# A change to a kernel

A Trainium2 kernel in Tile. Each change is traced through the code before it is run; then its result is given, and at the end why.

## The inputs

From the reference program:

~~~python
kernel_name = 'mk_adaln_d1_jaxref_r4_85f897'
~~~

The reference program's inputs, by name, type and shape:

~~~text
L0_attn_x: float32 [1, 2048, 1024]
L0_attn_Wq: float32 [1024, 1024]
L0_attn_Wk: float32 [1024, 256]
L0_attn_Wv: float32 [1024, 256]
L0_attn_Wo: float32 [1024, 1024]
L0_ffn_route_w: float32 [8, 1024]
L0_ffn_A: float32 [8, 16, 1024]
L0_ffn_Bw: float32 [8, 1024, 16]
L0_c: float32 [1, 1024]
L0_wmod: float32 [1024, 6144]
~~~

## The kernel

This version passes the check below. Parts that the changes do not touch are left out, as marked.

~~~python
import collections
import math
from contextlib import ExitStack
import concourse.bass as bass
import concourse.tile as tile
from concourse import mybir
from concourse.masks import make_identity
from concourse._compat import with_exitstack
F32 = mybir.dt.float32
BF16 = mybir.dt.bfloat16
AF = mybir.ActivationFunctionType
ALU = mybir.AluOpType
AX = mybir.AxisListType
PSUM = bass.MemoryType.PSUM
P = 128
T = 2048
D = 1024
NC = D // P
HD = 32
NG = 8
E, R = 8, 16
ER = E * R
QB = 512
NQB = T // QB
TB = 256
EPS = 1e-5
MASKED = -3.0e38
ROPE_BASE = 500000.0
NW = 5
# ... lines 30 to 39 stand in the diff
    "root": (0.0, "", (("act", 0.45),)),
    "step": (0.0, "", (("dve", 0.6),)),
    "apply": (0.0, "", (("act", 1.2),)),
    "mark": (0.0, "", ()),
    "flip": (0.45, "W", FLIP),
    "route": (0.95, "C", (("dve", 1.3),)),
    "flip_wh": (0.12, "W", (("act", 0.4),)),
# ... lines 47 to 49 left out
TAIL = (
    NORM + ("flip", "flip") + NORM + ("route", "flip", "flip", "flip_wh", "route", "low", "low_out")
    + ("flip_wh", "low", "low_out")
)
PRE = tuple(k for k in NORM for _ in range(2)) + ("mark",)
TO_ENGINE, TO_PE, BETWEEN = 0.25, 0.2, 0.15
class Plan:
    FIELDS = (
# ... lines 58 to 64 stand in the diff
ENGINE = {"dve": Plan.DVE, "act": Plan.ACT, "pool": Plan.POOL}
# ... lines 66 to 72 stand in the diff
    marks = [i for i, k in enumerate(trail) if k == "mark"] or [-1]
    used, freed = 0, 0
    at = []
    seen_marks = 0
    token = gates["taken"]
    tokens_for = {}
    if trail[: len(PRE)] == list(PRE):
        token += 2
        tokens_for[0] = token
    for p in parts:
# ... lines 83 to 85 left out
        if p.mark:
            wait = marks[seen_marks] + 1
            seen_marks += 1
        need.append(wait)
        at.append((used, freed, token))
        freed += p.frees
        if p.push[-len(PRE) :] == PRE or p.push[: len(PRE)] == PRE:
            token += 2
            tokens_for[len(trail) + (0 if p.push[: len(PRE)] == PRE else len(p.push) - len(PRE))] = token
        for k in p.push:
# ... lines 96 to 102 stand in the diff
        if form == "R":
            price = 0.225 if old != "R" else 0.03
        elif form == "C":
            price = 0.14 if old == "R" else 0.16 if old == "W" else 0.03
        else:
            price = 0.22 if old == "R" else 0.16 if old == "C" else 0.06
        s[FORM] = form
        at = s[PE] + price
        return ready if ready > at else at
    def use(s, engine, us, after):
# ... lines 113 to 123 left out
    def divide(s):
        s[LATER] -= 1
        if s[LATER]:
            done = use(s, DVE, 0.83, s[RD] + BETWEEN)
        else:
            s[DIVIDED] = use(s, POOL, 1.27, s[DVE] + 0.09 + BETWEEN)
        s[PATH] = ("V", s[PATH])
    def maxima(s):
        n, t, kc = ahead[s[MAXIMA]]
# ... lines 133 to 139 stand in the diff
            if kc == qb and not on_pe:
# ... lines 141 to 147 stand in the diff
        n = s[ROWS]
        s[PE] = start(s, "C", max(s[T0], s[MINUS][n])) + 0.3
        s[WORK] += 0.3
        done = use(s, ACT, 0.5, s[PE] + TO_ENGINE)
        read(s, done)
        s[MINUS] = s[MINUS][:n] + (done + TO_PE,) + s[MINUS][n + 1 :]
        s[ROWS] += 1
    def scores(s):
        n, kc = tiles[s[SCORED]]
        if kc == 0:
            s[NOW] = n
            flush(s)
        width = QB - max(0, kc * P - steps[n][0] * QB)
        s[PE] = start(s, "R", max(s[T0], s[T1], s[MINUS][n] - 0.00167 * width)) + 0.00209 * width
        s[WORK] += 0.00209 * width
        if kc >= 4 * steps[n][0]:
            s[PE] += 0.13
        free, s[ETS] = s[ETS][0], s[ETS][1:]
        after = max(s[PE] + TO_ENGINE, free)
        for pr in range(2):
# ... lines 168 to 174 stand in the diff
    def sums(s):
        i = s[SUMMED]
        n, kc = tiles[i]
        nk = 4 * (steps[n][0] + 1)
        width = QB - max(0, kc * P - steps[n][0] * QB)
        ready = et_ready(s, i)
        s[PE] = start(s, "C", max(ready + TO_PE, s[SUM_BANK] if kc == 0 else 0.0)) + 0.00167 * width
        s[WORK] += 0.00167 * width
        if kc == nk - 1:
            s[SUM_BANK] = use(s, ACT, 0.5, s[PE] + TO_ENGINE) + TO_PE
        adder, us = (DVE, 0.0043) if n == last_step else (POOL, 0.00875)
# ... lines 186 to 192 left out
    def shares(s):
        flush(s)
        n = s[SHARED]
        ready = max(s[T0], s[ACC] + TO_PE, et_ready(s, ends[n] - 1) + TO_PE)
        s[PE] = start(s, "C", ready) + 0.00167 * (QB + 384)
        s[WORK] += 0.00167 * (QB + 384)
        s[ACC_FREE] = s[PE] + TO_ENGINE
        free_et(s, s[PE], 2)
        s[RD] = use(s, ACT, 0.5, s[PE] + TO_ENGINE)
        read(s, s[RD])
        s[LATER] = 5
        s[SHARED] += 1
    def other(s):
# ... lines 206 to 212 stand in the diff
            ready = max(ready, s[PART] + TO_PE)
        if p.divided:
            ready = max(ready, s[DIVIDED] + TO_PE)
        s[PE] = start(s, p.form, ready) + p.cost
        s[WORK] += p.cost
        s[CREDIT] -= p.cost
        for _ in range(p.frees):
            s[QUEUE] = max(s[QUEUE], s[PE] + 0.3) + 1.5
# ... lines 221 to 227 stand in the diff
        s[FILL] += 1
    def evict(s, who):
        done, after = 0.0, s[PE] + TO_ENGINE
        for e, us in who:
            if e == "pool":
                use(s, POOL, us, done + BETWEEN)
            else:
                done = max(done, use(s, ENGINE[e], us, after))
        return done
# ... lines 237 to 243 stand in the diff
            s[BANK] = done + TO_PE
            s[PART] = max(s[PART], done)
            if trail[s[TRAIL]] == "low_out":
                s[TOKENS] += 1
        else:
            for e, took in who:
                s[PART] = use(s, ENGINE[e], took, s[PART] + BETWEEN)
        s[TRAIL] += 1
        s[PATH] = ("T", s[PATH])
    def choices(s):
        found = []
        free2 = max(s[T0], s[T1])
# ... lines 256 to 265 stand in the diff
            n, kc = tiles[s[SCORED]]
            if n < s[ROWS] and s[SCORED] - s[SUMMED] < 2 and not (s[SHARED] < n and kc > 1):
# ... lines 268 to 279 stand in the diff
            found.append((max(s[BANK], s[PART] + TO_PE), "T", follow))
        i = s[FILL]
        if i < len(parts):
            p = parts[i]
            if (
                p.when <= s[NOW] and need[i] <= s[TRAIL] and at[i][2] <= s[TOKENS]
                and len(s[COME]) >= at[i][0]
                and (s[CREDIT] > -3.0 or behind or s[OPEN])
# ... lines 288 to 293 stand in the diff
        due.append(starts[n + 1] + span * (kc + LEAD) / (4 * (steps[n][0] + 1)))
    due.append(len(ahead))
    s = [0.0] * len(Plan.FIELDS)
    s[FORM], s[OPEN] = "C", False
    for f in (MAXIMA, SCORED, SUMMED, ROWS, SHARED, FILL, TRAIL, LATER):
        s[f] = 0
    s[KNOWN] = known
# ... lines 301 to 307 stand in the diff
    WIDTH, GRAIN = 120, 0.4
    PACE_OTHER, PACE_MAXIMA = 0.3, 1.0
    waiting = {0: [s]}
    key = 0
    top = 0
    best = None
    while key <= top:
        states = waiting.pop(key, ())
        key += 1
# ... lines 317 to 319 left out
        for s in states:
# ... lines 321 to 324 left out
            mark = (s[MAXIMA], s[SCORED], s[SUMMED], s[ROWS], s[SHARED], s[FILL], s[TRAIL], s[FORM])
            if mark not in kept or lost < kept[mark][0]:
                kept[mark] = (lost, s)
        for _, s in sorted(kept.values(), key=lambda k: k[0])[:WIDTH]:
# ... lines 329 to 342 left out
            if not found:
                if s[TRAIL] < s[KNOWN] and not KINDS[trail[s[TRAIL]]][0]:
# ... lines 345 to 347 left out
                    waiting.setdefault(k if k >= key else key, []).append(s)
# ... lines 349 to 352 left out
            for ready, letter, act in found:
# ... lines 354 to 362 left out
                waiting.setdefault(k, []).append(new)
                if k > top:
                    top = k
    order = []
    path = best[PATH]
    while path:
        order.append(path[0])
        path = path[1]
# ... lines 371 to 388 left out
):
    nc = tc.nc
    ctx.enter_context(tc.manual_schedule())
    const = ctx.enter_context(tc.tile_pool(name="const", bufs=1))
    wpool = ctx.enter_context(tc.tile_pool(name="wpool", bufs=NW))
    xpool = ctx.enter_context(tc.tile_pool(name="xpool", bufs=NX))
    qpool = ctx.enter_context(tc.tile_pool(name="qpool", bufs=12))
    one = ctx.enter_context(tc.tile_pool(name="one", bufs=1))
    two = ctx.enter_context(tc.tile_pool(name="two", bufs=2))
    tiny = ctx.enter_context(tc.tile_pool(name="tiny", bufs=4))
    epool = ctx.enter_context(tc.tile_pool(name="epool", bufs=4))
    ps_s = ctx.enter_context(tc.tile_pool(name="ps_s", bufs=3, space=PSUM))
    ps_o = ctx.enter_context(tc.tile_pool(name="ps_o", bufs=1, space=PSUM))
# ... lines 402 to 421 left out
    nc.gpsimd.affine_select(
        out=causal, in_=causal, pattern=[[0, 1], [-1, P]], compare_op=ALU.is_ge,
        fill=MASKED, base=0, channel_multiplier=1,
# ... lines 425 to 436 left out
    for j in range(4):
        rows = slice(j * HD, (j + 1) * HD)
        for table, op, fill in ((pick, ALU.is_equal, 0.0), (later, ALU.is_ge, MASKED)):
# ... lines 440 to 450 left out
    sign = const.tile([P, 1], F32, name="sign")
    rot_sb = two.tile([P, 512], F32, tag="half", name="rot_sb", bufs=3)[:, :P]
    nc.scalar.dma_start(rot_sb, rot)
    nc.vector.tensor_reduce(sign, rot_sb, AX.X, ALU.add)
    nc.vector.tensor_scalar_mul(sign, sign, -1.0)
    ar_sb = const.tile([P, NC, ER + E], F32, name="ar_sb")
    bw_sb = const.tile([P, D], F32, name="bw_sb")
    gate = const.tile([P, D], F32, name="gate")
    mod_cols = {i: const.tile([P, NC], F32, tag=f"mod{i}", name=f"mod{i}") for i in (0, 1, 3, 4)}
    k_t = const.tile([P, 2, T], F32, name="k_t")
    v_sb = const.tile([P, T // P, NG, HD], F32, name="v_sb")
    q_t = {}
    class Stream:
        def __init__(self, pool, tag, depth):
# ... lines 465 to 472 stand in the diff
                load(t)
                self.tiles.append(t)
        def take(self, n=1):
            got = self.tiles[self.used : self.used + n]
            assert len(got) == n
            self.used += n
            return got
        def loaded(self):
            return self.used < len(self.tiles)
        def free(self, n=1):
            self.freed += n
            self.pump()
    weights = Stream(wpool, "w", NW)
    tokens = Stream(xpool, "x", NX)
    def want_wmod(i, half):
        for kp in range(NC // 2):
            col = i * D + half * 512
            src = wmod[kp * 2 * P : (kp + 1) * 2 * P, col : col + 512].rearrange(
# ... lines 491 to 496 stand in the diff
                src = w[kq * 512 : (kq + 1) * 512, :].rearrange("(k p) n -> p k n", p=P)
                weights.loads.append(([P, 4, 256], lambda t, s=src: nc.sync.dma_start(t, s)))
        for half in range(2):
            for kp in range(4):
                src = wq[kp * 2 * P : (kp + 1) * 2 * P, half * 512 : (half + 1) * 512].rearrange(
                    "(k p) n -> p k n", p=P
                )
                weights.loads.append(([P, 2, 512], lambda t, s=src: nc.sync.dma_start(t, s)))
    wo_quads = wo.rearrange("(a j h d) n -> a h j d n", a=2, j=4, h=4, d=HD)
    def want_wo(pairs):
        for nh in range(2):
            for mp in pairs:
                def load(t, nh=nh, mp=mp):
                    for i in range(2):
                        m = 2 * mp + i
                        nc.sync.dma_start(
                            t[:, i, :], wo_quads[m // 4, m % 4][:, :, nh * 512 : (nh + 1) * 512]
                        )
                weights.loads.append(([P, 2, 512], load))
    def want_token(t):
# ... lines 517 to 526 stand in the diff
    def by_columns(dst, left, right, start, stop):
        for j in range(4):
            rows = slice(j * HD, (j + 1) * HD)
            nc.tensor.matmul(dst[rows], left[:, rows], right, start=start, stop=stop)
    now = [-1]
    steps = [(qb, m) for qb in range(NQB) for m in range(NG)]
    def norm_stats(xt, name):
        stats = tiny.tile([P, 2, 6], F32, tag="stats", name=f"stats_{name}")
        for h in range(2):
            nc.vector.bn_stats(stats[:, h, :], xt[:, h * 512 : (h + 1) * 512])
# ... lines 537 to 543 left out
        nc.scalar.activation(r0, r0, AF.Exp, scale=-0.5)
# ... lines 545 to 565 left out
        nc.scalar.activation(xn, xt, AF.Identity, bias=off, scale=rstd)
# ... lines 567 to 575 left out
    def feature_major(dst, xn, kh, scale, shift, name):
        ps = bank(f"tr_{name}")
        for j in range(4):
            k = kh * 4 + j
            nc.tensor.transpose(ps[:, j * P : (j + 1) * P], xn[:, k * P : (k + 1) * P], ident)
        for j in range(4):
            k = kh * 4 + j
            modulate(dst[:, k, :], ps[:, j * P : (j + 1) * P], scale, shift, k)
    trail = []
    pause = (0.0, True)
    class Modulation:
# ... lines 587 to 593 stand in the diff
                Part(0.9, "W", True, (("dve", slow),), frees=4),
            ]
        def want(self):
            want_wmod(self.i, self.half)
        def pre(self):
            return []
        def main(self, following):
            i, half = self.i, self.half
            parts = weights.take(4)
# ... lines 603 to 611 left out
            rows = two.tile([P, 512], F32, tag="half", bufs=3, name=f"rows_{i}_{half}")
# ... lines 613 to 616 left out
            if i in mod_cols:
# ... lines 618 to 622 left out
                dst = mod_cols[i][:, half * 4 : half * 4 + 4]
# ... lines 624 to 627 left out
            else:
                nc.tensor.matmul(ps, ones_p, rows, start=True, stop=True)
                cols = slice(half * 512, (half + 1) * 512)
                sgn = two.tile([P, 512], F32, tag="half", bufs=3, name=f"gsgn_{i}_{half}")
                nc.vector.tensor_scalar(sgn, ps, 0.0, 2.0, ALU.is_ge, ALU.mult)
                nc.vector.tensor_scalar_add(sgn, sgn, -1.0)
                dst = gate[:, cols] if i == 2 else rows
                nc.vector.tensor_mul(dst, ps, sgn)
                nc.vector.scalar_tensor_tensor(dst, dst, 0.25, sgn, ALU.max, ALU.mult)
# ... lines 637 to 668 stand in the diff
            b = self.b
            def source(s):
                if s == 0 and not hasattr(self, "xt"):
                    self.xt = tokens.take(2)
                return self.xt[s]
            def finished():
                self.ready = True
            first, second = (
                norm_actions(lambda s=s: source(s), lambda s=s: source(s), f"a_{b}_{s}")
                for s in range(2)
# ... lines 679 to 777 stand in the diff
                for t in self.tiles:
                    for i in range(count):
                        last, kinds = i == count - 1, ()
                        if last and nh == 1:
                            if t == self.tiles[-2]:
                                kinds += push
                            if self.pairs[-1] == 3 and t in self.tiles[1::2]:
                                kinds += TAIL
                        out.append(
                            Part(
                                0.86, "C", last,
                                (("dve", 0.65), ("pool", 1.3)) if last else (),
                                chunks=len(self.pairs) if t == self.tiles[0] and i == 0 else 0,
                                frees=int(t == self.tiles[-1] and i % 2 == 1), push=kinds,
                                divided=i == 0, when=self.when,
                                token=1 if nh == 0 and i == 0 and self.pairs[0] == 0 else 0,
                            )
                        )
            return out
# ... lines 797 to 801 left out
        def pre(self):
            return []
        def main(self, following):
            count = len(self.pairs)
            for nh in range(2):
                w = weights.take(count)
                cols = slice(nh * 512, (nh + 1) * 512)
                for t in self.tiles:
# ... lines 810 to 814 left out
                    rows = slice(t % 4 * P, (t % 4 + 1) * P)
                    for i in range(2 * count):
                        m = 2 * self.pairs[0] + i
                        last = i == 2 * count - 1
# ... lines 819 to 853 left out
        xt = x1[t]
        st = {}
        def flip(kh):
            feature_major(h2(), xn(), kh, mod_cols[4], mod_cols[3], f"c_{t}_{kh}")
# ... lines 858 to 869 left out
            first = tiny.tile([P, 1], F32, tag="first", name=f"first_{t}")
# ... lines 871 to 896 left out
    def finale(step):
        w = weights.take(2)
        last = q_t[3, 3]
        sums = {}
# ... lines 901 to 909 left out
            tmp = two.tile([P, 512], F32, tag="half", name=f"az_{t}_{nh}", bufs=3)
# ... lines 911 to 913 left out
            et = epool.tile([P, 4, QB], F32, tag="et", name=f"spare_{t}")
# ... lines 915 to 962 left out
        issue(2, 6)
        issue(3, 4, 5)
        issue(1, 8, 9)
        issue(2, 7)
        issue(3, 6)
        issue(2, 8, 9)
# ... lines 969 to 988 stand in the diff
    def worker():
# ... lines 990 to 996 stand in the diff
            while item.when > now[0]:
                yield None, True
            yield from item.main(following)
            done.add(n)
    work = worker()
# ... lines 1002 to 1023 stand in the diff
        return [
            ps_s.tile([P, 2, QB], F32, tag="sc", name=f"{name}_{pr}") for pr in range(2)
        ]
    groups = [(j, slice(j * HD, (j + 1) * HD)) for j in range(4)]
    maxima = {}
    def maxima_units(n):
        qb, m = steps[n]
        def unit(t, kc):
            nk = QB if kc < qb else (t + 1) * P
# ... lines 1033 to 1036 left out
            on_pe = kc == qb == 0
# ... lines 1038 to 1058 left out
        units = [lambda t=t, kc=kc: unit(t, kc) for t in range(4) for kc in range(qb + 1)]
        return units
    def split_maxima(n):
        qb, m = steps[n]
# ... lines 1063 to 1071 left out
        ps = ps_s.tile([P, 2, QB], F32, tag="sc", name=f"nt_{n}")[:, 0, :]
# ... lines 1073 to 1078 left out
    class Attend:
# ... lines 1080 to 1110 left out
            et = epool.tile([P, 4, QB], F32, tag="et", name=f"et_{self.n}_{kc}")
# ... lines 1112 to 1117 left out
        def weighted_sum(self, kc):
            off, et = self.offset(kc), self.ets[kc]
            if kc == 0:
                self.po = ps_o.tile([P, QB], F32, tag="po", name=f"po_{self.n}")
# ... lines 1122 to 1129 left out
        def accumulate(self, kc):
            off, et = self.offset(kc), self.ets[kc]
            if kc == 1:
                self.acc = one.tile([P, 4, QB], F32, tag="acc", name=f"acc_{self.n}")
                first = self.ets[0]
# ... lines 1135 to 1139 left out
        def denominators(self):
            pd = ps_s.tile([P, 2, QB], F32, tag="sc", name=f"pd_{self.n}")[:, 0, :]
            parts = [(0, self.acc)]
            parts += [(self.offset(kc), self.ets[kc]) for kc in (self.nk - 2, self.nk - 1)]
            for i, (off, et) in enumerate(parts):
                for j, rows in groups:
                    nc.tensor.matmul(
                        pd[rows, off:], ones_p[:, :HD], et[:, j, off:],
                        start=(i == 0), stop=(i == 2),
                    )
            self.rd = one.tile([P, QB], F32, tag="rd", name=f"rd_{self.n}")
            nc.scalar.copy(self.rd, pd)
        def invert(self, i):
            part = self.rd[:, i * P : (i + 1) * P]
            nc.vector.reciprocal(part, part)
# ... lines 1155 to 1168 stand in the diff
        ahead += [(n, t, kc) for t in range(4) for kc in range(qb + 1)]
# ... lines 1170 to 1186 stand in the diff
    rates, at = [], 0
    for qb in range(NQB):
        nk = 4 * (qb + 1)
# ... lines 1190 to 1199 stand in the diff
    for letter in order:
        if letter == "V":
            later_on.pop(0)()
            continue
        if letter == "T":
            trail.pop(0)[1]()
            continue
        i = done_of[letter]
        done_of[letter] += 1
# ... lines 1209 to 1215 stand in the diff
            now[0] = n
            attend[n].weights(kc)
        elif letter == "P":
            n, kc = tiles[i]
            attend[n].weighted_sum(kc)
            attend[n].accumulate(kc)
        elif letter == "D":
            step = attend[i]
            step.denominators()
# ... lines 1225 to 1231 left out
    dense[0] = True
    now[0] = len(steps)
    finale(attend[-1])
def kernel(**inputs):
# ... lines 1236 to 1244 left out
    rows = np.arange(P) % (HD // 2)
# ... lines 1246 to 1267 left out
    for name, v in named.items():
        v = np.ascontiguousarray(v)
        arrays[f"in_{name}_dram"] = v
        args.append(
            nc.dram_tensor(
# ... lines 1273 to 1275 left out
    args.append(nc.dram_tensor("out_0_dram", (T, D), F32, kind="ExternalOutput").ap())
# ... lines 1277 to 1280 left out
~~~

## The check

Each version is built for the chip and then run in the instruction-level simulator with its race detector on. The run must end, and the outputs must be finite and agree with the reference within bounds. A version can fail by a data race, a semaphore race, a deadlock, NaN or inf, wrong values, a read of memory that it has not written, or a refusal by the build. The simulator fills memory that was never written with NaN and refuses most reads of bytes that still belong to an earlier tile. Tile gives a tile its slot at its first write; tiles of one tag take their slots in the order in which the code first writes them, while other ready work may be reordered; a deadlock over slots is found when the kernel is built. The race detector takes semaphore waits and drains, with what follows from them, as order. Queue order serves between TensorE's matmuls and transposes, except in the row-tile case below; on another engine it does not order a compute instruction's write after an earlier compute instruction's read, whatever the distance. It also counts as data races, when nothing orders them, two engines on one PSUM bank and 32-partition quadrant, reads included; two matmuls from different row tiles of one tiling mode into one bank and quadrant; and two Pool instructions in which different Q7 cores both read or both write the same 16 partitions, the cores being counted from each operand's start partition. A wait on an engine's compute instruction covers its earlier compute instructions. Most reads of SBUF or PSUM bytes last written under another tensor's name are refused, padding included.

## Change 1, to the kernel above

~~~diff
--- before.py
+++ after.py
@@ -30,10 +30,12 @@
 NX = 4
 LEAD = 3
 Part = collections.namedtuple(
-    "Part", "cost form last evict chunks frees mark push divided when token",
-    defaults=((), 0, 0, False, (), False, -1, 0),
+    "Part", "cost form last evict chunks frees mark push divided when token pair",
+    defaults=((), 0, 0, False, (), False, -1, 0, False),
 )
 FLIP = (("act", 0.9), ("dve", 0.8))
+TURN = (("dve", 1.4), ("pool", 2.6))
+PAIRED = 4
 NORM = ("stats", "root", "step", "apply")
 KINDS = {
     "stats": (0.0, "", (("dve", 1.6),)),
@@ -58,7 +60,7 @@
         "pe", "dve", "act", "pool", "form", "t0", "t1", "t2", "bank", "open", "part", "credit",
         "maxima", "scored", "summed", "rows", "shared", "fill", "trail", "known", "later", "rd",
         "divided", "ets", "sum_bank", "acc", "acc_free", "minus", "ready", "come", "queue", "now",
-        "tokens", "path", "work",
+        "tokens", "turned", "bank2", "path", "work",
     )
 for _i, _f in enumerate(Plan.FIELDS):
     setattr(Plan, _f.upper(), _i)
@@ -66,7 +68,7 @@
 def plan_order(parts, trail, steps, ahead, starts, tiles, ends, rates, gates):
     (PE, DVE, ACT, POOL, FORM, T0, T1, T2, BANK, OPEN, PART, CREDIT, MAXIMA, SCORED, SUMMED, ROWS,
      SHARED, FILL, TRAIL, KNOWN, LATER, RD, DIVIDED, ETS, SUM_BANK, ACC, ACC_FREE, MINUS, READY,
-     COME, QUEUE, NOW, TOKENS, PATH, WORK) = range(len(Plan.FIELDS))
+     COME, QUEUE, NOW, TOKENS, TURNED, BANK2, PATH, WORK) = range(len(Plan.FIELDS))
     trail = list(trail)
     known = len(trail)
     need = []
@@ -96,7 +98,8 @@
             if k == "mark":
                 marks.append(len(trail))
             trail.append(k)
-    phase_ends = gates["ends"]
+    unit_needs = gates["units"]
+    sums_need = gates["sums"]
     last_step = len(steps) - 1
     def start(s, form, ready):
         old = s[FORM]
@@ -133,7 +136,10 @@
         qb = steps[n][0]
         nk = QB if kc < qb else (t + 1) * P
         on_pe = kc == qb == 0
-        s[PE] = start(s, "R", max(s[T0], s[T1])) + 0.00167 * nk + (0.4 if on_pe else 0.0)
+        ready, turned = max(s[T0], s[T1]), unit_needs[s[MAXIMA]][1]
+        if turned:
+            ready = max(ready, s[TURNED][turned - 1] + TO_PE)
+        s[PE] = start(s, "R", ready) + 0.00167 * nk + (0.4 if on_pe else 0.0)
         s[WORK] += 0.00167 * nk
         for pr in range(2):
             after = s[PE] + TO_ENGINE
@@ -141,7 +147,7 @@
                 after = use(s, DVE, 0.4, after)
             read(s, use(s, DVE, 0.07 + 0.00208 * nk, after))
         s[MAXIMA] += 1
-        if s[MAXIMA] == starts[n + 1]:
+        if s[MAXIMA] - 1 == final[n]:
             done = use(s, POOL, 1.3, use(s, DVE, 0.15, 0.0) + BETWEEN)
             s[MINUS] = s[MINUS] + (done + TO_PE,)
     def rows(s):
@@ -168,7 +174,7 @@
             done = use(s, ACT, 0.07 + 0.00166 * width, after)
             read(s, done)
         s[READY] = s[READY][1:] + (done,)
-        s[CREDIT] = min(s[CREDIT], 4.0) + rates[s[SCORED]]
+        s[CREDIT] += rates[s[SCORED]]
         s[SCORED] += 1
     def et_ready(s, i):
         return s[READY][i - s[SCORED] + 4]
@@ -206,7 +212,7 @@
         i = s[FILL]
         p = parts[i]
         used, freed, _ = at[i]
-        ready = 0.0 if s[OPEN] else s[BANK]
+        ready = 0.0 if s[OPEN] else s[BANK2] if p.pair else max(s[BANK], s[BANK2])
         if p.chunks:
             ready = max(ready, s[COME][used - 1])
         if p.mark:
@@ -221,7 +227,11 @@
             s[COME] = s[COME] + (s[QUEUE] + 2.5,)
         s[OPEN] = not p.last
         if p.last:
+            if p.pair:
+                s[BANK2] = s[BANK]
             s[BANK] = evict(s, p.evict) + TO_PE
+            if p.evict == TURN:
+                s[TURNED] = s[TURNED] + (s[POOL],)
         if p.token < 0:
             s[TOKENS] += 1
         s[KNOWN] += len(p.push)
@@ -237,7 +247,7 @@
     def follow(s):
         us, form, who = KINDS[trail[s[TRAIL]]]
         if us:
-            s[PE] = start(s, form, max(s[BANK], s[PART] + TO_PE)) + us
+            s[PE] = start(s, form, max(s[BANK], s[BANK2], s[PART] + TO_PE)) + us
             s[WORK] += us
             s[CREDIT] -= us
             done = evict(s, who)
@@ -256,10 +266,7 @@
         m = s[MAXIMA]
         if m < len(ahead):
             n = ahead[m][0]
-            qb = steps[n][0]
-            first = m == starts[n] and steps[n][1] == 0
-            last = m + 1 == starts[n + 1]
-            if not (first and s[FILL] < phase_ends[qb]) and not (last and s[ROWS] < n):
+            if s[FILL] >= unit_needs[m][0] and not (m == final[n] and s[ROWS] < n):
                 if m - due[s[SCORED]] < 3:
                     found.append((free2, "M", maxima))
         if s[SCORED] < len(tiles):
@@ -268,12 +275,12 @@
                 found.append((max(free2, s[MINUS][n] - 0.8), "S", scores))
         if s[SUMMED] < s[SCORED]:
             n, kc = tiles[s[SUMMED]]
-            if not (s[SHARED] < n and kc == 1):
+            if not (s[SHARED] < n and kc == 1) and s[FILL] >= sums_need[s[SUMMED] > 0]:
                 found.append((et_ready(s, s[SUMMED]) + TO_PE, "P", sums))
         if s[SHARED] < last_step and s[SUMMED] >= ends[s[SHARED]]:
             found.append((max(s[T0], s[ACC] + TO_PE), "D", shares))
         r = s[ROWS]
-        if r < len(steps) and s[MAXIMA] >= starts[r + 1]:
+        if r < len(steps) and s[MAXIMA] > final[r]:
             found.append((max(s[T0], s[MINUS][r]), "R", rows))
         behind = s[SCORED] == len(tiles)
         if s[TRAIL] < s[KNOWN] and KINDS[trail[s[TRAIL]]][0] and not s[OPEN]:
@@ -288,6 +295,7 @@
             ):
                 found.append((0.0 if s[OPEN] else s[BANK], "F", other))
         return found
+    final = {n: m for m, (n, _, _) in enumerate(ahead)}
     due = []
     for n, kc in tiles:
         span = starts[n + 2] - starts[n + 1] if n < last_step else 0.0
@@ -301,7 +309,10 @@
     s[ETS] = (0.0,) * 4
     s[MINUS] = ()
     s[READY] = (0.0,) * 4
-    s[COME] = tuple(2.0 * i for i in range(NW))
+    s[COME] = (0.0,) * NW
+    s[CREDIT] = gates["credit"]
+    s[TURNED] = gates["turned"]
+    s[DVE], s[POOL], s[T2] = gates["busy"]
     s[NOW] = 0
     s[TOKENS] = gates["tokens"]
     s[PATH] = None
@@ -465,8 +476,8 @@
             self.pool, self.tag, self.depth = pool, tag, depth
             self.loads, self.tiles = [], []
             self.freed = self.used = 0
-        def pump(self):
-            while len(self.tiles) < min(len(self.loads), self.freed + self.depth):
+        def pump(self, most=1 << 30):
+            while len(self.tiles) < min(len(self.loads), self.freed + self.depth, most):
                 n = len(self.tiles)
                 shape, load = self.loads[n]
                 t = self.pool.tile(shape, F32, tag=self.tag, name=f"{self.tag}_{n}")
@@ -491,6 +502,25 @@
                 "(k p) n -> p k n", p=P
             )
             weights.loads.append(([P, 2, 512], lambda t, s=src: nc.sync.dma_start(t, s)))
+    resident = {}
+    def load_resident(kh):
+        rows = slice(kh * 512, (kh + 1) * 512)
+        t = epool.tile([P, 4, QB], F32, tag="et", name=f"vk_{kh}")
+        for i, w in enumerate((wv, wk)):
+            nc.sync.dma_start(
+                t[:, :, i * TB : (i + 1) * TB], w[rows, :].rearrange("(k p) n -> p k n", p=P)
+            )
+        resident["vk", kh] = t
+        for half in range(2):
+            for kp in (2 * kh, 2 * kh + 1):
+                t = qpool.tile([P, 2, QB], F32, tag="q", name=f"wq_{half}_{kp}")
+                nc.sync.dma_start(
+                    t,
+                    wq[kp * 2 * P : (kp + 1) * 2 * P, half * 512 : (half + 1) * 512].rearrange(
+                        "(k p) n -> p k n", p=P
+                    ),
+                )
+                resident["q", half, kp] = t
     def want_qkv():
         for w in (wv, wk):
             for kq in range(2):
@@ -517,10 +547,13 @@
         tokens.loads.append(
             ([P, D], lambda s, t=t: nc.sync.dma_start(s, x[t * P : (t + 1) * P, :]))
         )
-    dense = [True]
+    dense = [False]
+    pair = [True]
     count = [0]
     def bank(name):
         count[0] += 1
+        if pair[0] and count[0] % 2:
+            return ps_o.tile([P, QB], F32, tag="po", name=f"{name}_{count[0]}")
         if dense[0] and count[0] % 4:
             return ps_s.tile([P, 2, QB], F32, tag="sc", name=f"{name}_{count[0]}")[:, 0, :]
         return ps_f.tile([P, QB], F32, tag="f", name=f"{name}_{count[0]}")
@@ -587,7 +620,7 @@
         when = -1
         def __init__(self, i, half):
             self.i, self.half = i, half
-        def plan(self, first, push):
+        def plan(self, push):
             slow = 0.2 if self.i in mod_cols else 2.4
             return [
                 Part(1.7, "C", True, (("dve", 0.7),), chunks=4, push=push),
@@ -637,32 +670,61 @@
                 if i == 5:
                     nc.vector.tensor_mul(bw_sb[:, cols], bw_sb[:, cols], dst)
             yield 0.9, True
+    cs_of = {}
+    def load_rotation(b, n=1):
+        cols = slice(b * TB, (b + n) * TB)
+        if n == 1:
+            cs = one.tile([P, 2, TB], F32, tag="cs", name=f"cs_{b}")
+        else:
+            cs = one.tile([P, 4, QB], F32, tag="acc", name=f"cs_{b}")[:, :2, :]
+        nc.sync.dma_start(cs[:, 0, :], cos[:, cols])
+        nc.sync.dma_start(cs[:, 1, :], sin[:, cols])
+        for i in range(n):
+            cs_of[b + i] = cs[:, :, i * TB : (i + 1) * TB]
+        return cs
+    def sign_rotation(cs):
+        nc.scalar.activation(cs[:, 1, :], cs[:, 1, :], AF.Identity, scale=sign)
+    def rotary(ps, dst, b, name):
+        cs = cs_of[b]
+        tcos = two.tile([P, 2, TB], F32, tag="half", name=f"tcos_{name}", bufs=3)
+        swap = two.tile([P, 2, TB], F32, tag="half", name=f"swap_{name}", bufs=3)
+        ps3 = ps.rearrange("p (a n) -> p a n", a=2)
+        nc.vector.tensor_mul(tcos, ps3, cs[:, 0:1, :].to_broadcast([P, 2, TB]))
+        nc.vector.stream_shuffle(
+            swap.rearrange("p a n -> p (a n)"), ps, mask=[(i + HD // 2) % HD for i in range(HD)]
+        )
+        nc.gpsimd.tensor_mul(swap, swap, cs[:, 1:2, :].to_broadcast([P, 2, TB]))
+        nc.gpsimd.tensor_add(dst, tcos, swap)
     class Project:
         def __init__(self, b):
             self.b = b
             self.ready = False
             self.when = -1 if b < 2 else 0
-        def plan(self, first, push):
-            turn = (("dve", 1.4), ("pool", 2.6))
+            self.chunks = {}
+        def plan(self, push):
+            held = self.b < 2
             out = []
             for i in range(4):
-                out.append(Part(0.45, "W", True, FLIP, mark=(i == 0), token=-(i % 2)))
+                out.append(Part(0.45, "W", True, FLIP, mark=(i == 0), token=-(i % 2), pair=held))
             for kind in range(6):
                 for i in range(16):
                     last = i == 15
-                    if kind < 2:
+                    if held:
+                        chunks = frees = 0
+                    elif kind < 2:
                         chunks, frees = (2 if i == 0 else 0), int(i >= 8 and i % 4 == 3)
                     else:
                         chunks = 4 if kind % 2 == 0 and i == 0 else 0
                         frees = int(kind % 2 == 1 and i >= 8 and i % 2 == 1)
-                    evict = () if not last else turn if kind else (("act", 0.5),)
+                    evict = () if not last else TURN if kind else (("act", 0.5),)
                     out.append(
                         Part(0.43, "C", last, evict, chunks=chunks, frees=frees,
-                             push=push if last and not kind else ())
+                             push=push if last and not kind else (), pair=held and kind < PAIRED)
                     )
             return out
         def want(self):
-            want_qkv()
+            if self.b >= 2:
+                want_qkv()
             for s in range(2):
                 want_token(2 * self.b + s)
         def pre(self):
@@ -679,99 +741,125 @@
             )
             mixed = [a for pair in zip(first, second) for a in pair]
             return mixed + [("mark", finished)]
+        def take(self, kind, n, part=0):
+            if self.b >= 2:
+                self.chunks[kind] = weights.take(n)
+        def free(self):
+            if self.b >= 2:
+                weights.free()
+        def value_weights(self, k):
+            if self.b < 2:
+                return resident["vk", k // 4][:, k % 4, :TB]
+            return self.chunks["v"][k // 4][:, k % 4, :]
+        def key_weights(self, k, a):
+            if self.b < 2:
+                return resident["vk", k // 4][:, k % 4, TB + a * P : TB + (a + 1) * P]
+            return self.chunks["k"][k // 4][:, k % 4, a * P : (a + 1) * P]
+        def query_weights(self, half, k, col):
+            t = resident["q", half, k // 2] if self.b < 2 else self.chunks["q"][k // 2]
+            return t[:, k % 2, col : col + HD]
+        def start(self):
+            self.h_t = one.tile([P, NC, TB], F32, tag="h_t", name=f"h_t_{self.b}")
+        def flip(self, s, kh):
+            feature_major(
+                self.h_t[:, :, s * P : (s + 1) * P], self.xt[s], kh, mod_cols[1], mod_cols[0],
+                f"a_{self.b}_{s}_{kh}",
+            )
+        def value(self, ps, s, k):
+            by_columns(
+                ps[:, s * TB : (s + 1) * TB], self.h_t[:, k, s * P : (s + 1) * P],
+                self.value_weights(k), start=(k == 0), stop=(k == NC - 1),
+            )
+        def keep_values(self, ps):
+            b = self.b
+            nc.scalar.copy(
+                v_sb[:, 2 * b : 2 * b + 2, :, :], ps.rearrange("p (s g d) -> p s g d", s=2, d=HD)
+            )
+        def key(self, ps, a, k):
+            by_columns(
+                ps[:, a * TB : (a + 1) * TB], self.key_weights(k, a), self.h_t[:, k, :],
+                start=(k == 0), stop=(k == NC - 1),
+            )
+        def keep_keys(self, ps):
+            b = self.b
+            rotary(ps, k_t[:, :, b * TB : (b + 1) * TB], b, f"k_{b}")
+        def query(self, ps, half, h, k):
+            a = h % 2
+            for j in range(4):
+                nc.tensor.matmul(
+                    ps[j * HD : (j + 1) * HD, a * TB : (a + 1) * TB],
+                    self.query_weights(half, k, j * P + h * HD), self.h_t[:, k, :],
+                    start=(k == 0), stop=(k == NC - 1),
+                )
+        def query_tiles(self, half, hp):
+            key = (self.b // 2, 2 * half + hp)
+            if self.b % 2 == 0:
+                q_t[key] = qpool.tile([P, 2, QB], F32, tag="q", name=f"q_{key[0]}_{key[1]}")
+        def keep_queries(self, ps, half, hp):
+            b = self.b
+            o = (b % 2) * TB
+            dst = q_t[b // 2, 2 * half + hp][:, :, o : o + TB]
+            rotary(ps, dst, b, f"q_{b}_{half}_{hp}")
         def main(self, following):
             b = self.b
             while not self.ready:
                 yield pause
-            cols = slice(b * TB, (b + 1) * TB)
-            cs = one.tile([P, 2, TB], F32, tag="cs", name=f"cs_{b}")
-            nc.sync.dma_start(cs[:, 0, :], cos[:, cols])
-            nc.sync.dma_start(cs[:, 1, :], sin[:, cols])
-            h_t = one.tile([P, NC, TB], F32, tag="h_t", name=f"h_t_{b}")
+            if b >= 2:
+                cs = load_rotation(b)
+            self.start()
             for s in range(2):
                 for kh in range(2):
-                    feature_major(
-                        h_t[:, :, s * P : (s + 1) * P], self.xt[s], kh, mod_cols[1], mod_cols[0],
-                        f"a_{b}_{s}_{kh}",
-                    )
+                    self.flip(s, kh)
+                    if kh == 1:
+                        tokens.free()
                     yield 0.45, True
-                tokens.free()
-            nc.scalar.activation(cs[:, 1, :], cs[:, 1, :], AF.Identity, scale=sign)
-            w = weights.take(2)
+            if b >= 2:
+                sign_rotation(cs)
+            self.take("v", 2)
             ps = bank(f"pv_{b}")
             for s in range(2):
                 for k in range(NC):
-                    by_columns(
-                        ps[:, s * TB : (s + 1) * TB], h_t[:, k, s * P : (s + 1) * P],
-                        w[k // 4][:, k % 4, :], start=(k == 0), stop=(k == NC - 1),
-                    )
+                    self.value(ps, s, k)
                     if s == 1 and k % 4 == 3:
-                        weights.free()
+                        self.free()
                     last = s == 1 and k == NC - 1
                     if last:
-                        nc.scalar.copy(
-                            v_sb[:, 2 * b : 2 * b + 2, :, :],
-                            ps.rearrange("p (s g d) -> p s g d", s=2, d=HD),
-                        )
+                        self.keep_values(ps)
                         following()
                     yield 0.43, last
-            def rotary(ps, dst, name):
-                tcos = two.tile([P, 2, TB], F32, tag="half", name=f"tcos_{name}", bufs=3)
-                swap = two.tile([P, 2, TB], F32, tag="half", name=f"swap_{name}", bufs=3)
-                ps3 = ps.rearrange("p (a n) -> p a n", a=2)
-                nc.vector.tensor_mul(
-                    tcos, ps3, cs[:, 0:1, :].to_broadcast([P, 2, TB])
-                )
-                nc.vector.stream_shuffle(
-                    swap.rearrange("p a n -> p (a n)"), ps,
-                    mask=[(i + HD // 2) % HD for i in range(HD)],
-                )
-                nc.gpsimd.tensor_mul(swap, swap, cs[:, 1:2, :].to_broadcast([P, 2, TB]))
-                nc.gpsimd.tensor_add(dst, tcos, swap)
-            w = weights.take(2)
+            self.take("k", 2)
             ps = bank(f"pk_{b}")
             for a in range(2):
                 for k in range(NC):
-                    by_columns(
-                        ps[:, a * TB : (a + 1) * TB], w[k // 4][:, k % 4, a * P : (a + 1) * P],
-                        h_t[:, k, :], start=(k == 0), stop=(k == NC - 1),
-                    )
+                    self.key(ps, a, k)
                     if a == 1 and k % 4 == 3:
-                        weights.free()
+                        self.free()
                     last = a == 1 and k == NC - 1
                     if last:
-                        rotary(ps, k_t[:, :, cols], f"k_{b}")
+                        self.keep_keys(ps)
                     yield 0.43, last
             for half in range(2):
-                w = weights.take(4)
+                self.take("q", 4)
                 for hp in range(2):
-                    key = (b // 2, 2 * half + hp)
-                    if b % 2 == 0:
-                        q_t[key] = qpool.tile([P, 2, QB], F32, tag="q", name=f"q_{key[0]}_{key[1]}")
+                    self.query_tiles(half, hp)
+                    if 2 + 2 * half + hp >= PAIRED:
+                        pair[0] = False
                     ps = bank(f"pq_{b}_{half}_{hp}")
                     for a in range(2):
-                        h = 2 * hp + a
                         for k in range(NC):
-                            for j in range(4):
-                                col = j * P + h * HD
-                                nc.tensor.matmul(
-                                    ps[j * HD : (j + 1) * HD, a * TB : (a + 1) * TB],
-                                    w[k // 2][:, k % 2, col : col + HD], h_t[:, k, :],
-                                    start=(k == 0), stop=(k == NC - 1),
-                                )
-                            if h == 3 and k % 2 == 1:
-                                weights.free()
+                            self.query(ps, half, 2 * hp + a, k)
+                            if hp == a == 1 and k % 2 == 1:
+                                self.free()
                             last = a == 1 and k == NC - 1
                             if last:
-                                o = (b % 2) * TB
-                                rotary(ps, q_t[key][:, :, o : o + TB], f"q_{b}_{half}_{hp}")
+                                self.keep_queries(ps, half, hp)
                             yield 0.43, last
     x1 = {}
     class Output:
         def __init__(self, tiles, pairs=range(4)):
             self.tiles, self.pairs = tiles, pairs
             self.when = tiles[0] // 4 * NG + 2 * pairs[-1] + 3
-        def plan(self, first, push):
+        def plan(self, push):
             out = []
             count = 2 * len(self.pairs)
             for nh in range(2):
@@ -969,20 +1057,19 @@
         issue(3, 7, 8, 9)
     def outputs(block):
         return [Output([4 * block + 2 * i, 4 * block + 2 * i + 1]) for i in range(2)]
-    opening = Project(0)
-    start_items = [Modulation(i, half) for i in (1, 0) for half in range(2)]
-    start_items += [opening, Project(1)]
+    opening, second = Project(0), Project(1)
+    start_items = [Modulation(i, half) for half in range(2) for i in (1, 0)]
     early, late = outputs(0)
     m = {(i, half): Modulation(i, half) for i in (2, 3, 4, 5) for half in range(2)}
     phases = [
-        [Project(2), Project(3)],
+        [second, Project(2), Project(3)],
         [m[2, 0], Project(4), m[2, 1], m[4, 0], Project(5), m[4, 1], m[3, 0]],
         [m[3, 1], m[5, 0], m[5, 1], early, late, Project(6), Project(7)],
         outputs(1) + outputs(2)
         + [Output(range(12, 16), range(0, 2)), Output(range(12, 16), range(2, 3))],
     ]
     items = start_items + [i for ph in phases for i in ph]
-    for i in items:
+    for i in start_items + [opening] + items[len(start_items) :]:
         i.want()
     want_wo(range(3, 4))
     done = set()
@@ -990,7 +1077,7 @@
         for n, item in enumerate(items):
             nxt = items[n + 1] if n + 1 < len(items) else None
             def following(nxt=nxt):
-                if nxt is not None and nxt is not opening:
+                if nxt is not None and nxt is not second:
                     pre = nxt.pre()
                     if pre:
                         trail.extend(pre)
@@ -1002,22 +1089,67 @@
     def advance():
         step = next(work, None)
         return None if step is None or step[0] is None else step
-    def fill():
-        for _ in range(4):
+    def fill(n=1):
+        for _ in range(n + 4):
             step = advance()
             assert step is not None
-            if step[0]:
+            n -= bool(step[0])
+            if not n:
                 return step[0]
         raise AssertionError("the next part of an item cannot be issued yet")
-    def finish_items(last):
-        while last not in done:
-            step = advance()
-            if step is None:
-                return
-            if step[1]:
-                for _ in range(2):
-                    if trail:
-                        trail.pop(0)[1]()
+    def open_up():
+        tokens.pump(2)
+        weights.pump()
+        for _, act in opening.pre():
+            act()
+        fill(2)
+        load_resident(0)
+        tokens.pump()
+        cs = load_rotation(0, 2)
+        fill(2)
+        opening.start()
+        for s in range(2):
+            opening.flip(s, 0)
+        sign_rotation(cs)
+        for _, act in second.pre():
+            act()
+        banks = [
+            ps_s.tile([P, 2, QB], F32, tag="sc", name=f"open_{i}")[:, j, :]
+            for i in range(3) for j in range(2)
+        ]
+        def values(kh):
+            for s in range(2):
+                for k in range(4 * kh, 4 * kh + 4):
+                    opening.value(banks[0], s, k)
+        def keys(kh):
+            for a in range(2):
+                for k in range(4 * kh, 4 * kh + 4):
+                    opening.key(banks[1], a, k)
+        def queries(kh, i):
+            for a in range(2):
+                for k in range(4 * kh, 4 * kh + 4):
+                    opening.query(banks[2 + i], i // 2, 2 * (i % 2) + a, k)
+        values(0)
+        keys(0)
+        queries(0, 0)
+        fill(2)
+        load_resident(1)
+        for i in range(4):
+            opening.query_tiles(i // 2, i % 2)
+        queries(0, 1)
+        fill(2)
+        queries(0, 2)
+        for s in range(2):
+            opening.flip(s, 1)
+            tokens.free()
+        queries(0, 3)
+        values(1)
+        opening.keep_values(banks[0])
+        keys(1)
+        opening.keep_keys(banks[1])
+        for i in range(4):
+            queries(1, i)
+            opening.keep_queries(banks[2 + i], i // 2, i % 2)
     def quad(m, qb):
         return q_t[qb, m // 2][:, m % 2, :]
     def score_tiles(name):
@@ -1155,14 +1287,9 @@
         def divide(self):
             q = quad(self.m, self.qb)
             nc.gpsimd.tensor_mul(q, q, self.rd)
-    tokens.pump()
-    weights.pump()
-    for _, act in opening.pre():
-        act()
-    finish_items(len(start_items) - 1)
+    open_up()
     nc.scalar.dma_start(ar_sb, ar.rearrange("(k p) n -> p k n", p=P))
     nc.scalar.dma_start(bw_sb, bw)
-    dense[0] = False
     now[0] = 0
     ahead, units = [], []
     for n, (qb, m) in enumerate(steps):
@@ -1170,17 +1297,21 @@
         units += maxima_units(n)
     starts = [min(i for i, a in enumerate(ahead) if a[0] == n) for n in range(len(steps))]
     starts.append(len(ahead))
+    sooner = [0, 1, 4, 5, 2, 3, 6, 7]
+    ahead[:8], units[:8] = [ahead[i] for i in sooner], [units[i] for i in sooner]
+    final = {n: i for i, (n, _, _) in enumerate(ahead)}
     tiles = [(n, kc) for n in range(len(steps)) for kc in range(4 * (steps[n][0] + 1))]
     attend = [Attend(n) for n in range(len(steps))]
     ends = [sum(s.nk for s in attend[: n + 1]) for n in range(len(steps))]
-    parts, phase_ends, costs = [], [0], []
+    parts, phase_ends, costs, held = [], [0], [], {}
     for qb, ph in enumerate(phases):
         for item in ph:
             k = items.index(item) + 1
             nxt = items[k] if k < len(items) else None
-            parts += item.plan(k, PRE if isinstance(nxt, Project) else ())
+            held[item] = len(parts)
+            parts += item.plan(PRE if isinstance(nxt, Project) else ())
         phase_ends.append(len(parts))
-        new = parts[phase_ends[-2] :]
+        new = parts[held[items[items.index(second) + 1]] if qb == 0 else phase_ends[-2] :]
         costs.append(
             sum(p.cost for p in new) + sum(KINDS[k][0] for p in new for k in p.push)
         )
@@ -1190,10 +1321,26 @@
         due = ends[NG * (qb + 1) - 1] - (nk + LEAD if qb < NQB - 1 else 0)
         rates += [costs[qb] / (due - at)] * (due - at)
         at = due
-    gates = {"ends": phase_ends, "tokens": tokens.freed + NX, "taken": tokens.used}
+    needs = []
+    projects = [i for i in items if isinstance(i, Project) and i is not opening]
+    for n, t, kc in ahead:
+        qb, m = steps[n]
+        b = 2 * qb + t // 2
+        if b == 0:
+            needs.append((0, 0))
+            continue
+        upto = held[projects[b - 1]] + 4 + 16 * (3 + m // 2)
+        needs.append((upto, sum(p.evict == TURN for p in parts[:upto])))
+    gates = {
+        "units": needs, "sums": (held[second] + 4 + 16 * PAIRED, held[projects[1]]),
+        "tokens": tokens.freed + NX, "taken": tokens.used,
+        "busy": (1.7, 5.5, 2.0), "turned": (),
+        "credit": sum(p.cost for p in parts[: held[projects[1]]]),
+    }
     order, plan = plan_order(
         parts, [k for k, _ in trail], steps, ahead, starts, tiles, ends, rates, gates
     )
+    print("MODEL", {f: (round(plan[i],1) if isinstance(plan[i],float) else plan[i]) for i,f in enumerate(Plan.FIELDS) if f not in ("path","come","minus")}); print("ORDER","".join(order))
     later_on = []
     done_of = dict.fromkeys("MSPDRF", 0)
     filled = 0
@@ -1209,7 +1356,7 @@
         if letter == "M":
             units[i]()
             n = ahead[i][0]
-            if i + 1 == starts[n + 1]:
+            if i == final[n]:
                 split_maxima(n)
         elif letter == "S":
             n, kc = tiles[i]
~~~

### Trace

1. The hunks in order.
 - `Part` gains `pair`; `TURN` and `PAIRED = 4` are new. The field `pair` and `TURN` are planner data only; `main` also reads `PAIRED`, to set `pair[0]` False.
 - `Plan.FIELDS`, `plan_order`: `TURNED`, `BANK2`, `unit_needs`, `sums_need`, `final`, `gates["busy"]`, a new starting credit. They alter which order of letters is issued.
 - `pump(most)`: caps the tiles a stream loads.
 - `load_resident`: two `epool` tiles, tag `et` (4 slots), and eight `qpool` tiles, tag `q` (12 slots), filled from `wv`, `wk`, `wq`.
 - `bank`: `dense` starts False; `pair` sends odd counts to `ps_o`, tag `po`.
 - `Modulation.plan` loses an argument.
 - `Project`: rotation tables in `cs_of` (tag `acc` for blocks 0 and 1, tag `cs` later); value, key and query split into methods; weights resident for b < 2.
 - Item list: `opening` leaves the list, `second` heads phase 0; modulations run half by half.
 - `fill(n)`, `open_up` replace `finish_items`; `open_up` takes six PSUM outputs from `ps_s`, tag `sc`.
 - Maxima order permuted for the first eight units; gates computed; a print.

2. `load_resident` and tag `et`. `vk_0` and `vk_1` take two of four slots, both halves `t[:, :, 0:256]` and `t[:, :, 256:512]` written, so all bytes are covered. Does a score tile ask for a `vk` slot too early? Attend tiles 0 and 1 take the other two. Tile 2 needs SCORED - SUMMED < 2, so one sum is issued first, and that needs FILL >= `held[second] + 4 + 64`, past the value and key parts of `second` (indices 4 to 35). All reads of `vk_0` are therefore issued before. Closed by `sums_need[s[SUMMED] > 0]`.

3. Tag `q`. First writes: four `wq` tiles, four more, then `q_0_0` to `q_0_3`: 8 + 4 = 12 slots. Project(2) asks for four `q_1_*`; their slots come from `wq` tiles whose last reads are in Project(1), issued before. Index check: `resident["q", half, k // 2]` has k // 2 in 0..3; `load_resident(kh)` writes kp 0,1 then 2,3. Key and query reads at k 0..3 come after `load_resident(0)`, at k 4..7 after `load_resident(1)`. Closed.

4. The rotation table in tag `acc`. `load_rotation(0, 2)` writes `cs[:, 0, :]` and `cs[:, 1, :]`, 512 columns each. Block 1 reads `cs[:, :, 256:512]`. The next tile of the tag is `acc_0`, first written at kc == 1, which needs SUMMED > 0 and FILL >= `held[projects[1]]`, meaning all of `second` was issued. Closed.

5. The stream and `fill`. `tokens.pump(2)` then `opening.pre()` takes two; `tokens.pump()` gives four, `second.pre()` takes the other two. Modulations take 4 of 5 weight tiles and free 4. `fill(2)` drives one modulation, whose plan has two parts, both marked last. Order (1,0), (0,0), flip kh = 0, (1,1), (0,1), flip kh = 1: columns 0..3 of `mod_cols[0]` and `mod_cols[1]` exist before the first flips, and 4..7 before the second. Closed.

6. The modulations' PSUM banks during the opening: `bank` alternates between `po` and `f`, since `pair[0]` is True and `dense[0]` False. Neither touches `sc`. So the opening's own outputs have the three `sc` slots to themselves.

7. The opening's outputs. The lines are:
 `banks = [ ps_s.tile([P, 2, QB], F32, tag="sc", name=f"open_{i}")[:, j, :] for i in range(3) for j in range(2) ]`.
 How many tiles is that? The element expression is evaluated once per (i, j). At i = 0, j = 0 a tile is made and its half 0 kept; at i = 0, j = 1 another `ps_s.tile` call makes a second tile, and its half 1 is kept. Over 3 × 2 trips there are six calls, hence six tiles, not three tiles with two halves each. Each tile is 2 × 512 fp32 = 4 KiB per partition, two banks. Six would want 12 banks. The pool is `tc.tile_pool(name="ps_s", bufs=3, space=PSUM)`, so 3 slots, 6 banks of the 8 that the Trainium skill's PSUM page gives.

8. Do the lifetimes let three slots serve six tiles? First writes in program order:
 - `values(0)` writes banks[0], with start at k = 0 and stop only at k = 7: slot 0.
 - `keys(0)` writes banks[1]: slot 1.
 - `queries(0, 0)` writes banks[2]: slot 2.
 - `queries(0, 1)` writes banks[3]: a fourth slot is needed.
 Which of the first three can be given back by then? banks[0] is next accessed by `values(1)` and `opening.keep_values(banks[0])`, after `queries(0, 3)`. banks[1] is next accessed by `keys(1)` and `keep_keys`. banks[2] is next accessed by `queries(1, 0)` and `keep_queries`. All three have accessors later in the program than `queries(0, 1)`.

9. Could the scheduler break this by reordering? The release of a tile depends on all of its accessors. Finishing banks[0] needs `values(1)`, whose k = 4..7 read `self.h_t[:, 4..7, ...]` from the second flips and `vk_1`. Those do not need banks[3]. Yet `ctx.enter_context(tc.manual_schedule())` is in force, and the TensorE stream issues `queries(0, 1)` ahead of `values(1)`. `manual_schedule` keeps that order on TensorE, so `values(1)` cannot pass a `queries(0, 1)` that waits for a slot. The first write of banks[3] waits for a release of banks[0], banks[1] or banks[2]; each release waits for a matmul behind it on the same engine. That is a cycle, found at build.

10. Could the repeated name `open_0` make the second call return the same tile? The name is a label; slots are shared by tag and every `tile()` call allocates. Whether a repeated name is itself refused is not printed.

11. Remaining places. The first eight maxima units are reordered `[0, 1, 4, 5, 2, 3, 6, 7]` with `final` replacing `starts[n + 1]`; every n keeps its four units, so `split_maxima` runs after all of them. Unit needs for b = 1, m // 2 = 0 are `held + 4 + 48`: value, key and first query parts, of which the key and query parts write what the unit reads. `rotary` keeps PSUM off Pool: the two `nc.gpsimd` lines read `swap`, `tcos` and `cs`, all SBUF. No earlier fault.

12. Weighing. Space, ordering and index questions in steps 2 to 6 and 11 close. The slot cycle of steps 7 to 9 holds on the written TensorE order, which `manual_schedule` keeps, and arises in the opening, before any planned letter runs. A refusal over a duplicate name is a lesser possibility. The forecast is a deadlock over the `sc` slots.

Verdict before the run: it deadlocks (chance of passing: 5 in 100).

### Result

The version deadlocked.

~~~text
DeadlockException: Deadlock detected!
Tile open_1_337 (needed by I-476, InstMatmult from kernel.py::789) is waiting for a slot of tag 'sc' of pool 'ps_s' (bufs=3); all of that tag's slots are held by open_0_334, open_0_335, open_1_336.
Tile w_17_513 (needed by I-514, InstDMACopy from kernel.py::528) is waiting for a slot of tag 'w' of pool 'wpool' (bufs=5); all of that tag's slots are held by w_12_270, w_13_441, w_14_443, w_15_449, w_16_451.
If the tiles on a line above must be live at the same time, raise bufs= for their tag or give some of them another tag.
  line 1424, in kernel: with tile.TileContext(nc) as tc:
~~~

## Trying a fix

Steps 7 to 9 found it: `open_1_337` is `banks[3]`; `open_0_334`, `open_0_335` and `open_1_336` hold all three `sc` slots. `w_17_513` only queues behind it. Hidden beside it, the second column half's `start` clears the first's written-bits before k 4 to 7; that is mended too.

~~~diff
--- before.py
+++ after.py
@@ -769,5 +769,5 @@
             by_columns(
                 ps[:, s * TB : (s + 1) * TB], self.h_t[:, k, s * P : (s + 1) * P],
-                self.value_weights(k), start=(k == 0), stop=(k == NC - 1),
+                self.value_weights(k), start=(s == 0 and k == 0), stop=(k == NC - 1),
             )
         def keep_values(self, ps):
@@ -779,5 +779,5 @@
             by_columns(
                 ps[:, a * TB : (a + 1) * TB], self.key_weights(k, a), self.h_t[:, k, :],
-                start=(k == 0), stop=(k == NC - 1),
+                start=(a == 0 and k == 0), stop=(k == NC - 1),
             )
         def keep_keys(self, ps):
@@ -790,5 +790,5 @@
                     ps[j * HD : (j + 1) * HD, a * TB : (a + 1) * TB],
                     self.query_weights(half, k, j * P + h * HD), self.h_t[:, k, :],
-                    start=(k == 0), stop=(k == NC - 1),
+                    start=(a == 0 and k == 0), stop=(k == NC - 1),
                 )
         def query_tiles(self, half, hp):
@@ -1115,6 +1115,9 @@
             act()
         banks = [
-            ps_s.tile([P, 2, QB], F32, tag="sc", name=f"open_{i}")[:, j, :]
-            for i in range(3) for j in range(2)
+            t[:, j, :]
+            for t in [
+                ps_s.tile([P, 2, QB], F32, tag="sc", name=f"open_{i}") for i in range(3)
+            ]
+            for j in range(2)
         ]
         def values(kh):
~~~

Three tiles fill three slots, and their six halves are six separate banks, so no opening matmul waits for a later one. The first half's `start` clears the bank's bits once in each quadrant; the second half then overwrites its own columns and both halves add afterwards. New risks are a refusal of a group that begins without `start`, and faults later in the planned order, whose left-out lines cannot be checked. These leave moderate odds. Chance of passing: 66 in 100.

The patched version stopped with an error in the simulator.

~~~text
RuntimeError: I-632: start=False matmul into open_0_334 outside an open accumulation group in that PSUM bank (none started, already stopped, or the data belongs to another group): missing start=True?
~~~

### A second try, on top of the first

The slot deadlock is gone, but the first patch fell short. It gave each bank one `start` and left two `stop`s. The message says that I-632 adds into `open_0_334`, with `start` False, outside an open group in that bank. That tile holds `banks[0]` and `banks[1]`. `values(0)` starts `banks[0]` at s 0, k 0, and its s 1, k 0 joined the open group without complaint. In `values(1)`, s 0 reaches k 7 and stops the group; s 1 then continues at k 4 without a `start`. That is the likely I-632, by its distance after I-476. `key` and `query` have the same early stop, in the opening and in `main`. Both column halves share one group, so only the second half may stop it.

~~~diff
--- before.py
+++ after.py
@@ -769,5 +769,6 @@
             by_columns(
                 ps[:, s * TB : (s + 1) * TB], self.h_t[:, k, s * P : (s + 1) * P],
-                self.value_weights(k), start=(s == 0 and k == 0), stop=(k == NC - 1),
+                self.value_weights(k), start=(s == 0 and k == 0),
+                stop=(s == 1 and k == NC - 1),
             )
         def keep_values(self, ps):
@@ -779,5 +780,5 @@
             by_columns(
                 ps[:, a * TB : (a + 1) * TB], self.key_weights(k, a), self.h_t[:, k, :],
-                start=(a == 0 and k == 0), stop=(k == NC - 1),
+                start=(a == 0 and k == 0), stop=(a == 1 and k == NC - 1),
             )
         def keep_keys(self, ps):
@@ -790,5 +791,5 @@
                     ps[j * HD : (j + 1) * HD, a * TB : (a + 1) * TB],
                     self.query_weights(half, k, j * P + h * HD), self.h_t[:, k, :],
-                    start=(a == 0 and k == 0), stop=(k == NC - 1),
+                    start=(a == 0 and k == 0), stop=(a == 1 and k == NC - 1),
                 )
         def query_tiles(self, half, hp):
~~~

Each bank now has one group: started in every quadrant at the first half's k 0, stopped at the second half's k 7, read only afterwards. All k of both halves lie inside it, in the opening and in `main`. The arithmetic is unchanged, since the stop alters no data. What remains is a simulator that wants a stop on every column, or a fault later in the planned order; neither is indicated by the message. Chance of passing: 80 in 100.

The patched version passed the check.

The pass confirms three `sc` tiles and one group per bank, begun by the first half and stopped by the second. The patch cures both faults, adds no order and gives up no part of the change. The original starts never ran without the deadlock, so their fault rests on the PSUM rule. Flags changed for later blocks too; limiting them to block 0 is another place to mend. The patched version was not run on a chip.

## Why change 1 failed

The rule that decides the deadlock is one slot per live tile of a tag, from `bufs=3` and the message. Before the change, `bank` made one tile for each output, and that output was finished and evicted without waiting for matmuls of a later one.

A second rule governs the split sums. By the Trainium skill's PSUM page, a starting matmul clears the written-bits of the whole bank in the quadrants it writes, so a half left at k 3 would be overwritten at k 4 once the other half had started. Before the change each half ran k 0 to 7 before the next began, so nothing was resumed.

The stop is a matter for the simulator, which lets this kernel's matmuls without `start` run only in an open group of the bank. The same page says that the stop flag has no observable effect on hardware.

On a chip. The build stops while the instructions are being ordered, so no program exists and nothing reaches a chip.

The trace in hindsight. Steps 7 to 9 decided it and hold. Step 11 is false in "every n keeps its four units": that holds for qb = 0 only; later steps have 4 × (qb + 1), so 8, 12 and 16. The permuted eight units all have qb = 0, so its conclusion stands. Its "No earlier fault" is also false of the code: in `values(0)` the start at s 1, k 0 clears the bits of the unfinished s 0 half, and that matmul comes before the first write of banks[3]. Step 10's doubt is settled: two distinct tiles came from one given name, and the patched version, which uses each name once, passed. Step 5 rests partly on left-out modulation lines.

The trace never tested the split accumulation: it noted in step 8 that banks[0] has start at k = 0 and stop only at k = 7, but not that two column halves do this in one bank. The start flags were mended on the PSUM rule before any run reached them; that first try joined the two halves into one group but left both stops, which its run exposed, and the patched version passed with both mended.

To carry over. When a change allocates tiles inside a comprehension, count the `tile()` calls over all its loop variables and compare the tiles that stay live with `bufs` for the tag, at the first write of each. When it splits a sum into stages, check also which other sum starts or stops in the same PSUM bank and quadrant in between.
